# A change to a kernel

A Trainium2 kernel in raw Bass. Each change is traced through the code before it is run; then its result is given, and at the end why.

## The inputs

From the reference program:

~~~python
kernel_name = 'mk_conv_seq_d2_conv_nchw256_r2_a24d8c'
~~~

The reference program's inputs, by name, type and shape:

~~~text
x: float32 [8, 128, 32, 32]
L0_conv_theta_w: float32 [128, 128]
L0_conv_theta_b: float32 [128]
L0_conv_phi_w: float32 [128, 128]
L0_conv_phi_b: float32 [128]
L0_conv_g_w: float32 [128, 128]
L0_conv_g_b: float32 [128]
L0_conv_wz_w: float32 [128, 128]
L0_conv_wz_b: float32 [128]
L0_conv_w: float32 []
L1_conv_Wq: float32 [16, 128]
L1_conv_bq: float32 [16]
L1_conv_Wk: float32 [16, 128]
L1_conv_bk: float32 [16]
L1_conv_Wv: float32 [128, 128]
L1_conv_bv: float32 [128]
L1_conv_gamma: float32 []
L1_conv_Wf: float32 [128, 256]
L1_conv_bf: float32 [128]
~~~

## The kernel

This version passes the check below. Parts that the changes do not touch are left out, as marked.

~~~python
from contextlib import ExitStack
import concourse.bass as bass
from concourse import mybir
B, C, N, CK = 8, 128, 1024, 16
P = 128
HALF = N // 2
TPB = HALF // P
KT = N // P
CPB = 4
ROW = 32
BLOCKS = []
for _i in range(B + 2):
    if _i < B:
        BLOCKS.append((0, _i, 0))
    _between = [(1, _i - 2, 1)] if 0 <= _i - 2 else []
    _second = [(0, _i, 1)] if _i < B else []
    BLOCKS += _second + _between if _i == B - 1 else _between + _second
    if 0 <= _i - 1 < B:
        BLOCKS.append((1, _i - 1, 0))
UNITS = TPB * len(BLOCKS)
PERIOD = 16
LOOP_FROM = 20
LAST_STEP = UNITS + 5
def block_index(layer, b, h):
    return BLOCKS.index((layer, b, h))
def _schedule():
    at = {k: ([], []) for k in range(LAST_STEP)}
    def put(k, when, *groups):
        at[k][when].extend(groups)
    for n in range(4):
        put(n, 1, ("g", 0, n))
    put(5, 0, ("theta", 1, 0))
    put(5, 1, ("theta", 1, 1))
    put(6, 1, ("phi", 1, 0))
    put(7, 0, ("phi", 1, 1))
    put(8, 0, ("y", 0, 0))
    put(7, 1, ("g", 1, 0))
    put(8, 1, ("g", 1, 1))
    put(9, 0, ("g", 1, 2))
    put(9, 1, ("g", 1, 3))
    put(10, 0, ("z", 0, 0))
    put(10, 1, ("setup", 0, 0))
    put(11, 1, ("qk", 0, 0))
    put(12, 0, ("y", 0, 1))
    put(13, 0, ("z", 0, 1))
    put(14, 1, ("qk", 0, 1))
    put(15, 1, ("f", 0, 0))
    put(16, 0, ("theta", 2, 0))
    put(16, 1, ("v", 0, 0))
    put(17, 0, ("theta", 2, 1))
    put(17, 1, ("v", 0, 1))
    put(18, 0, ("phi", 2, 0))
    put(18, 1, ("v", 0, 2))
    put(19, 0, ("phi", 2, 1))
    put(19, 1, ("v", 0, 3))
    for i in range(2, B):
        k = LOOP_FROM + PERIOD * (i - 2)
        put(k, 0, ("y", i - 1, 0))
        put(k, 1, ("f", i - 2, 1))
        put(k + 1, 0, ("g", i, 0))
        put(k + 1, 1, ("z", i - 1, 0))
        put(k + 2, 0, ("g", i, 1))
        put(k + 2, 1, ("y", i - 1, 1))
        put(k + 3, 0, ("g", i, 2))
        put(k + 3, 1, ("g", i, 3))
        put(k + 4, 1, ("z", i - 1, 1))
        if i == B - 1:
            continue
        put(k + 6, 0, ("f", i - 1, 0))
        put(k + 7, 1, ("qk", i - 1, 0))
        put(k + 9, 1, ("qk", i - 1, 1))
        put(k + 11, 0, ("theta", i + 1, 0))
        put(k + 12, 0, ("theta", i + 1, 1))
        put(k + 13, 0, ("phi", i + 1, 0))
        put(k + 14, 0, ("phi", i + 1, 1))
        put(k + 8, 1, ("v", i - 1, 0))
        put(k + 10, 1, ("v", i - 1, 1))
        put(k + 14, 1, ("v", i - 1, 2))
        put(k + 15, 1, ("v", i - 1, 3))
    t = LOOP_FROM + PERIOD * (B - 3)
    put(t + 6, 0, ("f", B - 2, 0))
    put(t + 7, 1, ("qk", B - 2, 0))
    put(t + 8, 1, ("qk", B - 2, 1))
    put(t + 10, 1, ("y", B - 1, 0))
    put(t + 11, 0, ("v", B - 2, 0))
    put(t + 11, 1, ("v", B - 2, 1))
    put(t + 12, 0, ("z", B - 1, 0))
    put(t + 12, 1, ("v", B - 2, 2))
    put(t + 13, 0, ("f", B - 2, 1))
    put(t + 13, 1, ("v", B - 2, 3))
    put(t + 14, 1, ("y", B - 1, 1))
    put(t + 15, 1, ("qk", B - 1, 0))
    put(t + 17, 0, ("z", B - 1, 1))
    put(t + 17, 1, ("f", B - 1, 0))
    put(t + 17, 1, ("r", B - 3, 1))
    put(t + 18, 1, ("qk", B - 1, 1))
    put(t + 19, 1, ("r", B - 2, 0))
    for n in range(4):
        put(t + 20 + n, 1, ("v", B - 1, n))
    put(t + 24, 1, ("r", B - 2, 1))
    put(t + 25, 1, ("f", B - 1, 1))
    put(t + 27, 1, ("r", B - 1, 0))
    put(t + 30, 1, ("r", B - 1, 1))
    return at
SCHEDULE = _schedule()
ORDER = {}
for _k in range(LAST_STEP):
    for _g in SCHEDULE[_k][0] + SCHEDULE[_k][1]:
        ORDER[_g] = len(ORDER)
LATE = [gb for gb in range(len(BLOCKS)) if BLOCKS[gb][0] == 1 and gb <= 24]
TURNED = [gb for gb in range(len(BLOCKS)) if gb not in LATE]
LATE_STEPS = {gb: tuple(TPB * gb + 9 + j for j in range(CPB)) for gb in LATE}
LATE_STEPS[24] = (110, 111, 112, 113)
HURRIED = {0: (6, 6, 7, 7), 1: (10, 10, 11, 11), 24: (114, 114, 115, 115), 27: (116, 116, 117, 117), 30: (126, 126, 127, 127), 31: (128, 128, 130, 131)}
VALUE_STEPS = [HURRIED.get(gb, tuple(TPB * gb + (14 if gb in LATE else 6) + c for c in range(CPB))) for gb in range(len(BLOCKS))]
ASIDE = 24
VALUE_ORDER = sorted(range(len(BLOCKS)), key=lambda gb: VALUE_STEPS[gb])
SIDES = [gb for gb in VALUE_ORDER if gb != ASIDE]
R_STEPS = {TPB * gb + 6: gb for gb in TURNED if BLOCKS[gb][0] == 1 and gb != 27}
R_STEPS[116] = 27
FILLS = []
for _k in range(LAST_STEP):
    FILLS += [("late", gb, j) for gb in LATE for j in range(CPB) if LATE_STEPS[gb][j] == _k]
    if 0 <= _k - 1 < UNITS and (_k - 1) // TPB in TURNED:
        FILLS.append(("turned", _k - 1))
RING = [fill for fill in FILLS if fill[:2] != ("late", ASIDE)]
FULLS = 3
SPLIT_V = {k: (b, n // 2) for k in range(LAST_STEP) for kind, b, n in SCHEDULE[k][0] + SCHEDULE[k][1]
           if kind == "v" and n % 2 == 1}
SPLIT_X = {3: 1, 14: 2, **{LOOP_FROM + PERIOD * (i - 2) + 9: i + 1 for i in range(2, B - 1)}}
FETCH_X = {0: 0, 2: 1, **{LOOP_FROM + PERIOD * (i - 2) + 4: i for i in range(2, B)}}
KEEP_X = {1: 0, 5: 1, **{LOOP_FROM + PERIOD * (i - 2) + (9 if i == B - 1 else 8): i for i in range(2, B)}}
LOAD_X = {0: 1, 6: 2, **{LOOP_FROM + PERIOD * (i - 2) + 7: i + 1 for i in range(2, B - 1)}}
WARM_UP = 9
W_THETA, W_PHI, W_G, W_Z, W_F2, W_F1, W_V, W_Q = range(0, 8 * P, P)
W_K = W_Q + CK
W_COLS = 7 * P + 2 * CK
SPLIT_COLS = 5 * P
def build(nc, x, x_tiles, weights_t, columns, qk_bias, g_bias, gates, out, turned):
    f32, f32r = mybir.dt.float32, mybir.dt.float32r
    ALU, ACT, AX = mybir.AluOpType, mybir.ActivationFunctionType, mybir.AxisListType
    with ExitStack() as ctx:
        def sb(name, shape, dt=f32):
            return ctx.enter_context(nc.sbuf_tensor(name, shape, dt))
        def sem(name):
            return ctx.enter_context(nc.semaphore(name))
        w_all = sb("w_all", [P, W_COLS])
        w_parts = sb("w_parts", [P, 2, SPLIT_COLS], f32r)
        w_hi, w_lo = w_parts[:, 0, :], w_parts[:, 1, :]
        wqk = sb("wqk", [P, 2, 4, CK])
        wqk_hi = sb("wqk_hi", [P, P], f32r)
        wqk_lo = sb("wqk_lo", [P, P], f32r)
        wv = sb("wv", [P, P])
        wv_parts = sb("wv_parts", [P, 2, P], f32r)
        f_bias = sb("f_bias", [P, 1])
        g_bias_rows = sb("g_bias_rows", [P, P])
        col = sb("col", [P, 5])
        qk_b = sb("qk_b", [P, 3])
        gate = sb("gate", [P, 2])
        keep = sb("keep", [P, 2])
        ident = sb("ident", [P, P])
        ones = sb("ones", [P, P])
        ones_r = sb("ones_r", [P, P], f32r)
        warm = sb("warm", [P, 1])
        x_raw = sb("x_raw", [P, N])
        x_hi = sb("x_hi", [P, N], f32r)
        x_lo = sb("x_lo", [P, N], f32r)
        x_keep_0 = sb("x_keep_0", [P, N])
        x_keep = sb("x_keep", [P, N])
        theta_hi = sb("theta_hi", [P, N], f32r)
        theta_lo = sb("theta_lo", [P, N], f32r)
        phi_hi = sb("phi_hi", [P, N], f32r)
        phi_lo = sb("phi_lo", [P, N], f32r)
        proj_full = sb("proj_full", [P, 2, HALF])
        values_full = sb("values_full", [P, N])
        g_hi = sb("g_hi", [P, N], f32r)
        g_lo = sb("g_lo", [P, N], f32r)
        v_hi = sb("v_hi", [P, N], f32r)
        v_lo = sb("v_lo", [P, N], f32r)
        qk_op = [sb("qk_op_0", [P, N], f32r), sb("qk_op_1", [P, N], f32r)]
        k_op = [sb("k_op_0", [P, N], f32r), sb("k_op_1", [P, N], f32r)]
        qk_low = sb("qk_low", [P, HALF], f32r)
        fulls = sb("fulls", [P, FULLS, N])
        pt_hi = sb("pt_hi", [P, 2, KT, HALF], f32r)
        pt_lo = sb("pt_lo", [P, 2, KT, HALF], f32r)
        neg_max = sb("neg_max", [P, 16])
        log_sum = sb("log_sum", [P, 2, TPB])
        shift = sb("shift", [P, 2, TPB])
        shift_parts = sb("shift_parts", [P, 2, 2, 2, 2])
        row_sum = sb("row_sum", [P, 4, TPB])
        r_inv = sb("r_inv", [P, 4, TPB])
        r_hi = sb("r_hi", [P, TPB], f32r)
        r_lo = sb("r_lo", [P, TPB])
        ut = sb("ut", [P, 2, HALF])
        y_full = sb("y_full", [P, HALF])
        y_hi = sb("y_hi", [P, HALF], f32r)
        y_lo = sb("y_lo", [P, HALF], f32r)
        z_full = sb("z_full", [P, HALF])
        z_hi = sb("z_hi", [P, N], f32r)
        z_lo = sb("z_lo", [P, N], f32r)
        f_part = sb("f_part", [P, N])
        o_sb = sb("o_sb", [P, N])
        g_hi_0 = sb("g_hi_0", [P, N], f32r)
        g_lo_0 = sb("g_lo_0", [P, N], f32r)
        diag_hi, diag_lo, r_rows = x_hi[:, 0:HALF], x_lo[:, 0:HALF], proj_full[:, 0, :]
        def theta_of(b):
            return (v_hi, v_lo) if b == 0 else (theta_hi, theta_lo)
        def phi_of(b):
            return (z_hi, z_lo) if b == 0 else (phi_hi, phi_lo)
        def g_of(b):
            return (g_hi_0, g_lo_0) if b == 0 else (g_hi, g_lo)
        def v_of(b):
            return (g_hi, g_lo) if b == B - 1 else (g_hi_0, g_lo_0) if b % 2 else (v_hi, v_lo)
        def f_of(b):
            return x_raw if b == B - 1 else x_keep_0 if b % 2 else f_part
        scores = ctx.enter_context(nc.psum_tensor("scores", [P, 2, N], f32))
        trans = ctx.enter_context(nc.psum_tensor("trans", [P, N], f32))
        accum = ctx.enter_context(nc.psum_tensor("accum", [P, HALF], f32))
        misc = ctx.enter_context(nc.psum_tensor("misc", [P, HALF], f32))
        weights_loaded = sem("weights_loaded")
        rest_loaded = sem("rest_loaded")
        small_loaded = sem("small_loaded")
        x_loaded = sem("x_loaded")
        ident_ready = sem("ident_ready")
        consts_ready = sem("consts_ready")
        w_split = sem("w_split")
        rest_split = sem("rest_split")
        wqk_made = sem("wqk_made")
        wqk_split = sem("wqk_split")
        setup_done = sem("setup_done")
        wv_split = sem("wv_split")
        x_split = sem("x_split")
        x_fetched = sem("x_fetched")
        x_kept = sem("x_kept")
        scores_ready = sem("scores_ready")
        max_ready = sem("max_ready")
        probs_ready = sem("probs_ready")
        trans_ready = sem("trans_ready")
        pt_hi_ready = sem("pt_hi_ready")
        pt_lo_ready = sem("pt_lo_ready")
        pv_done = sem("pv_done")
        accum_drained = sem("accum_drained")
        r_inv_ready = sem("r_inv_ready")
        misc_ready = sem("misc_ready")
        misc_drained = sem("misc_drained")
        qk_hi_ready = sem("qk_hi_ready")
        k_cleared = sem("k_cleared")
        k_copied = [sem("k_copied_0"), sem("k_copied_1")]
        proj_split = sem("proj_split")
        first_ready = sem("first_ready")
        first_hi = sem("first_hi")
        x_first = [sem("x_first_0"), sem("x_first_1")]
        x_first_hi = sem("x_first_hi")
        r_split = sem("r_split")
        keep_made = sem("keep_made")
        diag_ready = sem("diag_ready")
        g_biased = sem("g_biased")
        v_copied = sem("v_copied")
        g_split = sem("g_split")
        v_split = sem("v_split")
        y_split = sem("y_split")
        z_split = sem("z_split")
        last_scaled = sem("last_scaled")
        out_ready = sem("out_ready")
        log_ready = sem("log_ready")
        shift_split = sem("shift_split")
        shift_out = [sem("shift_out_0"), sem("shift_out_1")]
        shift_in = [sem("shift_in_0"), sem("shift_in_1")]
        late_scores_ready = sem("late_scores_ready")
        late_ready = sem("late_ready")
        late_hi_ready = sem("late_hi_ready")
        late_lo_ready = sem("late_lo_ready")
        stored = [sem("stored_0"), sem("stored_1")]
        def units(k):
            return k + 1
        def banks(k, bank):
            return 2 * (TPB * TURNED.index(k // TPB) + k % TPB) + bank + 1
        def late(gb, j):
            return CPB * LATE.index(gb) + j + 1
        def pairs(gb, pair):
            return 2 * LATE.index(gb) + pair + 1
        def sums(gb):
            return TURNED.index(gb) + 1
        def turned_second(gb):
            return sum(1 for n in TURNED if BLOCKS[n][0] == 1 and n <= gb)
        def drained(gb):
            return VALUE_ORDER.index(gb) + 1
        def chunks(gb, c):
            return CPB * VALUE_ORDER.index(gb) + c + 1
        def side(gb):
            return SIDES.index(gb) % 2
        def side_free(engine, gb):
            n = SIDES.index(gb)
            if n >= 2:
                engine.wait_ge(pv_done, chunks(SIDES[n - 2], CPB - 1))
        def pair_tiles(gb, j):
            if gb == ASIDE:
                tiles = ((theta_hi, theta_lo), (phi_hi, phi_lo), (x_hi, x_lo), (g_hi, g_lo))[j]
                return tuple(tile[:, :] for tile in tiles)
            return tuple(pt[:, side(gb), 2 * j:2 * j + 2, :].rearrange("p n q -> p (n q)") for pt in (pt_hi, pt_lo))
        def pair_free(engine, gb, j):
            if gb == ASIDE and j < 2:
                engine.wait_ge(scores_ready, units(TPB * block_index(0, B - 1, 1) + TPB - 1))
            elif gb == ASIDE:
                engine.wait_ge(*((misc_ready, groups(("g", B - 1, 3))) if j == 2 else
                                 (pv_done, chunks(block_index(0, B - 1, 1), CPB - 1))))
            elif j == 0:
                side_free(engine, gb)
        def groups(group):
            return ORDER[group] + 1
        def halves(b, h, each=1):
            return each * (2 * b + h + 1)
        def projection(kind, b, h):
            return 8 * b + 4 * (kind == "phi") + 2 * h + 2
        def cols(h):
            return slice(h * HALF, (h + 1) * HALF)
        def f(ap):
            return ap.bitcast(f32)
        def steps(engine, emit):
            for k in range(LAST_STEP):
                emit(k)
        def full_of(fill):
            if fill[:2] == ("late", ASIDE):
                return x_raw[:, :] if fill[2] % 2 else proj_full[:, :, :].rearrange("p h n -> p (h n)")
            return fulls[:, RING.index(fill) % FULLS, :]
# ... lines 326 to 339 left out
        def late_fills(k):
            return [(gb, j) for gb in LATE for j in range(CPB) if LATE_STEPS[gb][j] == k]
        def slot(gb):
            layer, _, h = BLOCKS[gb]
            return 2 * layer + h
        def last_result(pair):
            return scores[:, 0, pair * HALF:pair * HALF + 2 * P]
        def last_cols(pair):
            return slice(HALF + pair * 2 * P, HALF + (pair + 1) * 2 * P)
        def drained_block(k):
            ended = [gb for gb in range(len(BLOCKS)) if VALUE_STEPS[gb][-1] == k - 1]
            return ended[0] if ended else None
        def quarter_free(engine, kind, b, h):
            if kind == "g" and b == 1:
                engine.wait_ge(g_split, halves(0, h, 2))
            elif kind == "g" and b > 1:
                engine.wait_ge(v_split, halves(b - 2, h, 2))
            elif kind == "v" and b < B - 1:
                engine.wait_ge(g_split, halves(b + 1, h, 2))
            elif kind == "v":
                engine.wait_ge(v_split, halves(b - 1, h, 2))
        def value_quarter(quarter):
            full = values_full[:, :].rearrange("p (q n c) -> p q n c", q=4, n=2)
            main, cross = (misc[:, :].rearrange("p (n s c) -> p n s c", n=2, s=2)[:, :, s, :] for s in (0, 1))
            return full[:, quarter, :, :], main, cross
        def summed_block(k):
            gb, off = divmod(k - 5, TPB)
            return gb if off == 0 and gb in TURNED else None
        block = ctx.enter_context(nc.Block())
        @block.sync
        def _(sp):
            for h in range(2):
                sp.dma_start(x_raw[:, cols(h)], x_tiles[0, :, cols(h)]).then_inc(x_first[h], 16)
            sp.dma_start(col[:, :], columns).then_inc(small_loaded, 16)
            sp.dma_start(qk_b[:, :], qk_bias).then_inc(small_loaded, 16)
            sp.dma_start(gate[:, :], gates.partition_broadcast(P)).then_inc(small_loaded, 16)
            sp.dma_start(g_bias_rows[:, :], g_bias.partition_broadcast(P)).then_inc(small_loaded, 16)
            sp.dma_start(w_all[:, 2 * P:W_COLS], weights_t[:, 2 * P:W_COLS]).then_inc(rest_loaded, 16)
            def emit(k):
                if k in LOAD_X:
                    b = LOAD_X[k]
                    sp.wait_ge(x_split, 2 * b)
                    sp.dma_start(x_raw[:, :], x_tiles[b]).then_inc(x_loaded, 16)
                if k in FETCH_X:
                    b = FETCH_X[k]
                    if b == 1:
                        sp.wait_ge(x_fetched, 16)
                    if b >= 2:
                        sp.wait_ge(misc_drained, groups(("z", b - 1, 1)))
                    dst = x_keep_0 if b == 0 else x_keep
                    sp.dma_start(dst[:, :], x[b]).then_inc(x_fetched, 16)
                for kind, b, h in SCHEDULE[k][0] + SCHEDULE[k][1]:
                    if kind == "qk":
                        both, keys = qk_op[b % 2], k_op[b % 2]
                        if b == 0 or b == 1:
                            sp.wait_ge(k_cleared, 4)
                        sp.wait_ge(misc_drained, groups((kind, b, h)))
                        sp.dma_start(f(keys[0:3 * CK, cols(h)]), f(both[4 * CK:7 * CK, cols(h)])).then_inc(k_copied[h], 16)
                for gb in LATE:
                    _, b, h = BLOCKS[gb]
                    rows = turned[b, h]
                    for pair in range(2):
                        if k == TPB * gb + 3 + 2 * pair:
                            sp.wait_ge(shift_split, 3 * pairs(gb, pair))
                            sp.dma_start(rows[pair].rearrange("r t p -> p (r t)"), shift_parts[:, h, pair, :, :].rearrange("p r t -> p (r t)"),
                                         allow_slow_non_contiguous=True).then_inc(shift_out[pair], 16)
                    if k == TPB * gb + 7:
                        for pair in range(2):
                            sp.wait_ge(shift_out[pair], 16 * (LATE.index(gb) + 1))
                        sp.dma_start(f(qk_op[b % 2][3 * CK:3 * CK + 2, cols(h)]).rearrange("r (q c) -> r q c", q=2),
                                     rows.rearrange("q r t p -> r q (t p)")).then_inc(shift_in[h], 16)
                gb = drained_block(k)
                if gb in LATE:
                    _, b, h = BLOCKS[gb]
                    sp.wait_ge(accum_drained, drained(gb))
                    sp.dma_start(out[b, :, cols(h)], o_sb[:, cols(h)]).then_inc(stored[h], 16)
                elif gb is not None and BLOCKS[gb][0] == 1:
                    _, b, h = BLOCKS[gb]
                    sp.wait_ge(out_ready, turned_second(gb))
                    if gb < len(BLOCKS) - 1:
                        sp.dma_start(out[b, :, cols(h)], o_sb[:, cols(h)]).then_inc(stored[h], 16)
                    else:
                        sp.dma_start(out[b, :, last_cols(0)], o_sb[:, last_cols(0)]).then_inc(stored[h], 16)
                        sp.wait_ge(out_ready, turned_second(gb) + 1)
                        sp.dma_start(out[b, :, last_cols(1)], o_sb[:, last_cols(1)]).then_inc(stored[h], 16)
            steps(sp, emit)
            sp.wait_ge(stored[0], 16 * B)
            sp.wait_ge(stored[1], 16 * (B + 1))
        @block.tensor
        def _(pe):
            def three(dst, hi_l, lo_l, hi_r, lo_r):
                nc.tensor.matmul(dst, hi_l, hi_r, start=True, stop=False)
                nc.tensor.matmul(dst, hi_l, lo_r, start=False, stop=False)
                return nc.tensor.matmul(dst, lo_l, hi_r, start=False, stop=True)
            def unit_scores(k):
                layer, b, h = BLOCKS[k // TPB]
                t = k % TPB
                if k >= 2:
                    pe.wait_ge(probs_ready, units(k - 2))
                if t == 0 and layer == 0:
                    pe.wait_ge(proj_split, projection("phi", b, 0))
                if t == 0 and layer == 1:
                    pe.wait_ge(misc_drained, groups(("qk", b, 1)))
                    pe.wait_ge(k_cleared, 4)
                    for half in range(2):
                        pe.wait_ge(k_copied[half], 16 * (b + 1))
                for half in range(2):
                    if t == 0 and layer == 0 and half == 1:
                        pe.wait_ge(proj_split, projection("phi", b, 1))
                    dst = scores[:, k % 2, cols(half)]
                    if layer == 0:
                        queries = slice((TPB * h + t) * P, (TPB * h + t + 1) * P)
                        (t_hi, t_lo), (p_hi, p_lo) = theta_of(b), phi_of(b)
                        last = three(dst, t_hi[:, queries], t_lo[:, queries], p_hi[:, cols(half)], p_lo[:, cols(half)])
                    else:
                        q0 = h * HALF + t * P
                        last = nc.tensor.matmul(dst, qk_op[b % 2][:, q0:q0 + P], k_op[b % 2][:, cols(half)],
                                                start=True, stop=True)
                last.then_inc(scores_ready, 1)
            def trans_free(fill, bank):
                n = FILLS.index(fill) - 1
                if n >= 0 and FILLS[n][0] == "turned":
                    pe.wait_ge(pt_lo_ready, banks(FILLS[n][1], bank))
                elif n >= 0 and bank == 0:
                    pe.wait_ge(late_ready, late(*FILLS[n][1:]))
            def unit_transposes(k):
                pe.wait_ge(probs_ready, units(k))
                full = full_of(("turned", k))
                for bank in range(2):
                    trans_free(("turned", k), bank)
                    for n in range(4 * bank, 4 * bank + 4):
                        last = nc.tensor.transpose(trans[:, n * P:(n + 1) * P], full[:, n * P:(n + 1) * P],
                                                   ident[:, :])
                    last.then_inc(trans_ready, 1)
            def late_scores(gb, j):
                _, b, h = BLOCKS[gb]
                pe.wait_ge(shift_in[h], 16 * (b + 1))
                for bank in range(2):
                    trans_free(("late", gb, j), bank)
                    tile = slice((2 * j + bank) * P, (2 * j + bank + 1) * P)
                    last = nc.tensor.matmul(trans[:, cols(bank)], k_op[b % 2][:, tile], qk_op[b % 2][:, cols(h)],
                                            start=True, stop=True)
                last.then_inc(late_scores_ready, 1)
            def value_chunk(gb, c):
                layer, b, h = BLOCKS[gb]
                hi, lo = g_of(b) if layer == 0 else v_of(b)
                last_block = gb == len(BLOCKS) - 1
                if gb in LATE:
                    pe.wait_ge(late_lo_ready, late(gb, c))
                if c == 0:
                    if gb in TURNED and not last_block:
                        pe.wait_ge(pt_lo_ready, banks(TPB * gb + TPB - 1, 1))
                    pe.wait_ge(g_split if layer == 0 else v_split, halves(b, 1, 2))
                    if drained(gb) > 1 and not last_block:
                        pe.wait_ge(accum_drained, drained(gb) - 1)
                tiles, queries = range(2 * c, 2 * c + 2), slice(0, HALF)
                if last_block:
                    pair, part = divmod(c, 2)
                    pe.wait_ge(pt_lo_ready, banks(TPB * gb + 2 * pair + 1, part))
                    tiles, queries = range(4 * part, 4 * part + 4), slice(pair * 2 * P, (pair + 1) * 2 * P)
                dst = last_result(pair) if last_block else accum[:, :]
                for n in tiles:
                    tile = slice(n * P, (n + 1) * P)
                    if gb == ASIDE:
                        p_hi, p_lo = (part[:, cols(n % 2)] for part in pair_tiles(gb, n // 2))
                    else:
                        p_hi, p_lo = pt_hi[:, side(gb), n, queries], pt_lo[:, side(gb), n, queries]
                    nc.tensor.matmul(dst, hi[:, tile], p_hi, start=(n == 0), stop=False)
                    nc.tensor.matmul(dst, hi[:, tile], p_lo, start=False, stop=False)
                    last = nc.tensor.matmul(dst, lo[:, tile], p_hi, start=False, stop=(n == KT - 1))
                last.then_inc(pv_done, 1)
            def small(group):
                kind, b, h = group
                if ORDER[group]:
                    pe.wait_ge(misc_drained, ORDER[group])
                if kind in ("theta", "phi"):
                    w0 = W_THETA if kind == "theta" else W_PHI
                    pe.wait_ge(x_split, 2 * (b + 1))
                    last = three(misc[:, :], w_hi[:, w0:w0 + P], w_lo[:, w0:w0 + P], x_hi[:, cols(h)], x_lo[:, cols(h)])
                elif kind in ("g", "v"):
                    if kind == "g":
                        pe.wait_ge(x_split, 2 * (b + 1))
                        m_hi, m_lo, w = x_hi, x_lo, w_parts[:, :, W_G:W_G + P]
                    else:
                        if (b, h) == (0, 0):
                            pe.wait_ge(wv_split, 2)
                        pe.wait_ge(z_split, halves(b, h // 2, 2))
                        m_hi, m_lo, w = z_hi, z_lo, wv_parts[:, :, :]
                    for n in range(2):
                        tile = slice((2 * h + n) * P, (2 * h + n + 1) * P)
                        c0 = 2 * n * P
                        nc.tensor.matmul(misc[:, c0:c0 + 2 * P], m_hi[:, tile], w, start=True, stop=False)
                        last = nc.tensor.matmul(misc[:, c0:c0 + P], m_lo[:, tile], w[:, 0, :], start=False, stop=True)
                elif kind == "y":
                    pe.wait_ge(accum_drained, drained(block_index(0, b, h)))
                    for n in range(4):
                        last = nc.tensor.transpose(misc[:, n * P:(n + 1) * P], ut[:, h, n * P:(n + 1) * P], ident[:, :])
                elif kind == "z":
                    pe.wait_ge(y_split, halves(b, h, 2))
                    last = three(misc[:, :], w_hi[:, W_Z:W_Z + P], w_lo[:, W_Z:W_Z + P], y_hi[:, :], y_lo[:, :])
                elif kind == "qk":
                    if (b, h) == (0, 0):
                        pe.wait_ge(wqk_split, 2)
                    pe.wait_ge(z_split, halves(b, h, 2))
                    last = three(misc[:, :], wqk_hi[:, :], wqk_lo[:, :], z_hi[:, cols(h)], z_lo[:, cols(h)])
                elif kind == "f":
                    last = three(misc[:, :], w_hi[:, W_F2:W_F2 + P], w_lo[:, W_F2:W_F2 + P],
                                 z_hi[:, cols(h)], z_lo[:, cols(h)])
                elif kind == "r":
                    pe.wait_ge(diag_ready, 2 * turned_second(block_index(1, b, h)))
                    nc.tensor.matmul(misc[:, :], ones_r[:, :], diag_hi, start=True, stop=False)
                    last = nc.tensor.matmul(misc[:, :], ones_r[:, :], diag_lo, start=False, stop=True)
                else:
                    pe.wait_ge(consts_ready, 4)
                    nc.tensor.matmul(misc[:, 0:P], w_all[:, W_V:W_V + P], w_all[:, W_F1:W_F1 + P], start=True, stop=True)
                    last = nc.tensor.matmul(misc[:, P:P + 1], w_all[:, W_F1:W_F1 + P], col[:, 3:4],
                                            start=True, stop=True)
                last.then_inc(misc_ready, 1)
            pe.wait_ge(consts_ready, 2)
            for _ in range(WARM_UP):
                nc.tensor.matmul(misc[:, :], ones_r[:, :], ones_r[:, :].unsqueeze(1).broadcast_to([P, 4, P]),
                                 start=True, stop=True)
            pe.wait_ge(w_split, 2)
            for h in range(2):
                pe.wait_ge(x_split, h + 1)
                for i, w0 in enumerate((W_THETA, W_PHI)):
                    three(scores[:, i, cols(h)], w_hi[:, w0:w0 + P], w_lo[:, w0:w0 + P],
                          x_hi[:, cols(h)], x_lo[:, cols(h)]).then_inc(first_ready, 1)
            def emit(k):
                if 0 <= k < UNITS:
                    unit_scores(k)
                if k == 0:
                    pe.wait_ge(rest_split, 2)
                    pe.wait_ge(ident_ready, 2)
                before, after = SCHEDULE[k]
                for group in before:
                    small(group)
                chunks_now = [(gb, c) for gb in range(len(BLOCKS)) for c in range(CPB) if VALUE_STEPS[gb][c] == k]
                turns = 0 <= k - 1 < UNITS and (k - 1) // TPB in TURNED
                for gb, c in chunks_now:
                    value_chunk(gb, c)
                if turns and late_fills(k):
                    for gb, j in late_fills(k):
                        late_scores(gb, j)
                    for group in after:
                        small(group)
                    unit_transposes(k - 1)
                    return
                if turns and not chunks_now:
                    unit_transposes(k - 1)
                for group in after:
                    small(group)
                for gb, j in late_fills(k):
                    late_scores(gb, j)
                if turns and chunks_now:
                    unit_transposes(k - 1)
            steps(pe, emit)
        @block.scalar
        def _(act):
            act.dma_start(w_all[:, 0:2 * P], weights_t[:, 0:2 * P]).then_inc(weights_loaded, 16)
            act.wait_ge(consts_ready, 1)
            nc.scalar.preload_act_table_set("natural_log_exp_and_others")
            nc.scalar.activation(warm[:, :], ones[:, 0:1], ACT.Exp)
            for h in range(2):
                act.wait_ge(x_first[h], 16)
                nc.scalar.activation(x_hi[:, cols(h)], x_raw[:, cols(h)], ACT.Copy).then_inc(x_first_hi, 1)
            act.wait_ge(small_loaded, 64)
            for n, (h, i) in enumerate(((0, 0), (0, 1), (1, 0), (1, 1))):
                act.wait_ge(first_ready, n + 1)
                hi, _ = theta_of(0) if i == 0 else phi_of(0)
                nc.scalar.activation(hi[:, cols(h)], scores[:, i, cols(h)], ACT.Identity,
                                     bias=col[:, i:i + 1]).then_inc(first_hi, 1)
            def unit_exp(k):
                gb, t = divmod(k, TPB)
                act.wait_ge(max_ready, units(k))
                if t == 0:
                    before = [n for n in range(gb) if slot(n) == slot(gb)]
                    if before and before[-1] in TURNED:
                        act.wait_ge(r_inv_ready, sums(before[-1]))
                    elif before:
                        act.wait_ge(log_ready, pairs(before[-1], 1))
                if gb in TURNED:
                    full_free(act, ("turned", k))
                    result = full_of(("turned", k))
                else:
                    result = scores[:, k % 2, :]
                nc.scalar.activation(result, scores[:, k % 2, :], ACT.Exp, bias=neg_max[:, k % 16:k % 16 + 1],
                                     accum_out=row_sum[:, slot(gb), t:t + 1]).then_inc(probs_ready, 1)
            def pair_log(gb, pair):
                at = slice(2 * pair, 2 * pair + 2)
                act.wait_ge(probs_ready, units(TPB * gb + 2 * pair + 1))
                if pairs(gb, pair) > 4:
                    act.wait_ge(shift_split, 3 * (pairs(gb, pair) - 4))
                nc.scalar.activation(log_sum[:, BLOCKS[gb][2], at], row_sum[:, slot(gb), at], ACT.Ln).then_inc(log_ready, 1)
            def unit_hi(k):
                gb, t = divmod(k, TPB)
                for bank in range(2):
                    act.wait_ge(trans_ready, banks(k, bank))
                    if t == 0 and bank == 0:
                        side_free(act, gb)
                    nc.scalar.activation(pt_hi[:, side(gb), 4 * bank:4 * bank + 4, t * P:(t + 1) * P],
                                         trans[:, cols(bank)].rearrange("p (n q) -> p n q", n=4),
                                         ACT.Copy).then_inc(pt_hi_ready, 1)
            def late_exp(gb, j):
                act.wait_ge(late_scores_ready, late(gb, j))
                full_free(act, ("late", gb, j))
                nc.scalar.activation(full_of(("late", gb, j)), trans[:, :], ACT.Exp).then_inc(late_ready, 1)
            def small(group):
                kind, b, h = group
                if kind not in ("theta", "phi", "v", "qk", "f", "r"):
                    return
                act.wait_ge(misc_ready, groups(group))
                if kind == "v":
                    quarter, main, _ = value_quarter(h)
                    if h % 2 == 0:
                        quarter_free(act, kind, b, h // 2)
                    nc.scalar.activation(quarter, main, ACT.Copy).then_inc(v_copied, 1)
                    return
                if kind in ("theta", "phi"):
                    c = 0 if kind == "theta" else 1
                    if projection(kind, b, h) > 4:
                        act.wait_ge(proj_split, projection(kind, b, h) - 4)
                    nc.scalar.activation(proj_full[:, h, :], misc[:, :], ACT.Identity,
                                         bias=col[:, c:c + 1]).then_inc(misc_drained, 1)
                elif kind == "qk":
                    nc.scalar.activation(qk_low[:, :], misc[:, :], ACT.Identity, scale=qk_b[:, 1:2],
                                         bias=qk_b[:, 2:3]).then_inc(qk_hi_ready, 1)
                elif kind == "f":
                    if b > 1 and b != B - 1:
                        act.wait_ge(accum_drained, drained(block_index(1, b - 2, h)))
                    if (b, h) == (0, 0):
                        act.wait_ge(setup_done, 1)
                    nc.scalar.activation(f_of(b)[:, cols(h)], misc[:, :], ACT.Identity,
                                         bias=f_bias[:, :]).then_inc(misc_drained, 1)
                else:
                    if (b, h) == (5, 1):
                        act.wait_ge(late_lo_ready, late(ASIDE, CPB - 1))
                    nc.scalar.activation(r_rows, misc[:, :], ACT.Copy).then_inc(misc_drained, 1)
            def keep_x(b):
                act.wait_ge(x_fetched, 16 * (b + 1))
                dst = x_keep_0 if b == 0 else x_keep
                nc.scalar.activation(dst[:, :], dst[:, :], ACT.Identity, scale=keep[:, 0:1],
                                     bias=keep[:, 1:2]).then_inc(x_kept, 1)
            def emit(k):
                gb = drained_block(k)
                if gb is not None and BLOCKS[gb][0] == 0:
                    _, b, h = BLOCKS[gb]
                    act.wait_ge(pv_done, chunks(gb, CPB - 1))
                    if b > 0:
                        act.wait_ge(misc_ready, groups(("y", b - 1, h)))
                    nc.scalar.activation(ut[:, h, :], accum[:, :], ACT.Copy).then_inc(accum_drained, 1)
                before, after = SCHEDULE[k]
                for gb, j in late_fills(k - 1):
                    if gb != ASIDE:
                        late_exp(gb, j)
                if 0 <= k - 2 < UNITS and (k - 2) // TPB in TURNED:
                    unit_hi(k - 2)
                first = bool(before and after and before[0][0] == "phi" and (k - 1) // TPB in LATE)
                if first:
                    for group in before:
                        small(group)
                if 0 <= k - 1 < UNITS:
                    unit_exp(k - 1)
                    gb, t = divmod(k - 1, TPB)
                    if gb in LATE and t % 2:
                        pair_log(gb, t // 2)
                if not first:
                    for group in before:
                        small(group)
                for gb, j in late_fills(k):
                    if gb == ASIDE:
                        late_exp(gb, j)
                for group in after:
                    small(group)
                if k in KEEP_X:
                    if k == 1:
                        act.wait_ge(keep_made, 2)
                    keep_x(KEEP_X[k])
            steps(act, emit)
        @block.vector
        def _(dve):
            nc.vector.memset(ones[:, :], 1.0).then_inc(consts_ready, 1)
            nc.vector.memset(ones_r[:, :].bitcast(f32), 1.0).then_inc(consts_ready, 1)
            nc.vector.memset(wqk[:, :, :, :], 0.0).then_inc(wqk_made, 1)
            dve.wait_ge(weights_loaded, 16)
            nc.vector.tensor_copy(w_hi[:, 0:2 * P], w_all[:, 0:2 * P]).then_inc(w_split, 1)
            dve.wait_ge(w_split, 1)
            nc.vector.tensor_tensor(w_lo[:, 0:2 * P], w_all[:, 0:2 * P], f(w_hi[:, 0:2 * P]),
                                    ALU.subtract).then_inc(w_split, 1)
            for h in range(2):
                dve.wait_ge(x_first_hi, h + 1)
                nc.vector.tensor_tensor(x_lo[:, cols(h)], x_raw[:, cols(h)], f(x_hi[:, cols(h)]),
# ... lines 732 to 754 left out
            def unit_max(k):
                dve.wait_ge(scores_ready, units(k))
                if k >= 16:
                    gb = k // TPB - 4
                    if gb in LATE:
                        dve.wait_ge(shift_split, 3 * pairs(gb, 1))
                    dve.wait_ge(probs_ready, units(k - 16))
                nc.vector.tensor_reduce(neg_max[:, k % 16:k % 16 + 1], scores[:, k % 2, :], AX.X, ALU.max,
                                        negate=True).then_inc(max_ready, 1)
            def unit_lo(k):
                gb, t = divmod(k, TPB)
                for bank in range(2):
                    dve.wait_ge(pt_hi_ready, banks(k, bank))
                    if t == 0 and bank == 0:
                        side_free(dve, gb)
                    at = (slice(None), side(gb), slice(4 * bank, 4 * bank + 4), slice(t * P, (t + 1) * P))
                    nc.vector.tensor_tensor(pt_lo[at], trans[:, cols(bank)].rearrange("p (n q) -> p n q", n=4),
                                            f(pt_hi[at]), ALU.subtract).then_inc(pt_lo_ready, 1)
            def late_lo(gb, j):
                dve.wait_ge(late_hi_ready, late(gb, j))
                pair_free(dve, gb, j)
                hi, lo = pair_tiles(gb, j)
                nc.vector.tensor_tensor(lo, full_of(("late", gb, j)), f(hi), ALU.subtract).then_inc(late_lo_ready, 1)
            def small(group):
# ... lines 779 to 781 left out
                if kind == "qk":
                    dve.wait_ge(qk_hi_ready, halves(b, h))
                    nc.vector.scalar_tensor_tensor(qk_op[b % 2][:, cols(h)], misc[:, :], qk_b[:, 0:1], f(qk_low[:, :]),
                                                   ALU.add, ALU.subtract).then_inc(misc_drained, 1)
# ... lines 786 to 799 left out
                elif kind == "y":
                    if 2 * b + h:
                        dve.wait_ge(y_split, halves(b, h, 2) - 2)
                    gb = block_index(0, b, h)
                    dve.wait_ge(r_inv_ready, sums(gb))
# ... lines 805 to 807 left out
                elif kind == "z":
                    if 2 * b + h:
                        dve.wait_ge(z_split, halves(b, h, 2) - 2)
                    dve.wait_ge(x_kept, b + 1)
                    keep_of = x_keep_0 if b == 0 else x_keep
# ... lines 813 to 874 left out
        def _(pool):
            nc.gpsimd.memset(ident[:, :], 0.0).then_inc(ident_ready, 1)
            def round_to(hi, full):
                return nc.gpsimd.tensor_copy(hi, full)
            def split_x(b):
                pool.wait_ge(x_loaded, 16 * b)
                pool.wait_ge(misc_ready, groups(("g", b - 1, 3)))
                round_to(x_hi[:, :], x_raw[:, :]).then_inc(x_split, 1)
                pool.wait_ge(x_split, 2 * b + 1)
                nc.gpsimd.tensor_tensor(x_lo[:, :], x_raw[:, :], f(x_hi[:, :]), ALU.subtract).then_inc(x_split, 1)
            def parts(full, hi, lo, done, count):
                round_to(hi, full).then_inc(done, 1)
                pool.wait_ge(done, count - 1)
                nc.gpsimd.tensor_tensor(lo, full, f(hi), ALU.subtract).then_inc(done, 1)
            def small(group):
# ... lines 890 to 901 left out
                if kind == "g":
                    if b > 1:
                        pool.wait_ge(pv_done, chunks(block_index(0, b - 1, 1), CPB - 1))
                    hi, lo = g_of(b)
                    parts(values_full[:, cols(h)], hi[:, cols(h)], lo[:, cols(h)], g_split, halves(b, h, 2))
                elif kind == "y":
                    if 2 * b + h:
                        last = ("z", b, 0) if h else ("z", b - 1, 1)
                        pool.wait_ge(misc_ready, groups(last))
                    parts(y_full[:, :], y_hi[:, :], y_lo[:, :], y_split, halves(b, h, 2))
                else:
                    if b > 0:
                        readers = [(kind, b - 1, h) for kind in ("qk", "f")] + [("v", b - 1, 2 * h + 1)]
                        last = max(readers, key=ORDER.get)
                        pool.wait_ge(misc_ready, groups(last))
                    parts(z_full[:, :], z_hi[:, cols(h)], z_lo[:, cols(h)], z_split, halves(b, h, 2))
            def split_v(b, h):
                pool.wait_ge(misc_drained, groups(("v", b, 2 * h + 1)))
                if b > 0:
                    last = (0, 0, 1) if b == 1 else (0, b, 1) if b == B - 1 else (1, b - 2, 1)
                    pool.wait_ge(pv_done, chunks(block_index(*last), CPB - 1))
                hi, lo = v_of(b)
                parts(values_full[:, cols(h)], hi[:, cols(h)], lo[:, cols(h)], v_split, halves(b, h, 2))
            def split_shift(gb, pair):
                at, n = slice(2 * pair, 2 * pair + 2), 3 * pairs(gb, pair)
# ... lines 927 to 937 left out
            def late_hi(gb, j):
                pool.wait_ge(late_ready, late(gb, j))
                pair_free(pool, gb, j)
                hi, _ = pair_tiles(gb, j)
                nc.gpsimd.tensor_copy(hi, full_of(("late", gb, j))).then_inc(late_hi_ready, 1)
# ... lines 943 to 997 left out
def kernel(x, L0_conv_theta_w, L0_conv_theta_b, L0_conv_phi_w, L0_conv_phi_b, L0_conv_g_w, L0_conv_g_b,
# ... lines 999 to 1003 left out
    def a(v):
        return np.asarray(v)
# ... lines 1006 to 1026 left out
    args = [nc.dram_tensor(f"{name}_dram", v.shape, mybir.dt.from_np(v.dtype), kind="ExternalInput").ap()
            for name, v in arrays.items()]
    out = nc.dram_tensor("out_dram", (B, C, N), mybir.dt.float32, kind="ExternalOutput").ap()
    turned = nc.dram_tensor("turned", (B, 2, 2, 2, 2, P), mybir.dt.float32, kind="Internal").ap()
# ... lines 1031 to 1034 left out
~~~

## The check

Each version is built for the chip and then run in the instruction-level simulator with its race detector on. The run must end, and the outputs must be finite and agree with the reference within bounds. A version can fail by a data race, a semaphore race, a deadlock, NaN or inf, wrong values, a read of memory that it has not written, or a refusal by the build. The simulator fills memory that was never written with NaN and refuses most reads of bytes that still belong to an earlier tile.

## Change 1, to the kernel above

~~~diff
--- before.py
+++ after.py
@@ -60,10 +60,10 @@
         put(k + 1, 0, ("g", i, 0))
         put(k + 1, 1, ("z", i - 1, 0))
         put(k + 2, 0, ("g", i, 1))
-        put(k + 2, 1, ("y", i - 1, 1))
+        put(k + (4 if i == 2 else 2), 1, ("y", i - 1, 1))
         put(k + 3, 0, ("g", i, 2))
         put(k + 3, 1, ("g", i, 3))
-        put(k + 4, 1, ("z", i - 1, 1))
+        put(k + 6 if i == 2 else k + 4, 1, ("z", i - 1, 1))
         if i == B - 1:
             continue
         put(k + 6, 0, ("f", i - 1, 0))
@@ -111,7 +111,7 @@
 TURNED = [gb for gb in range(len(BLOCKS)) if gb not in LATE]
 LATE_STEPS = {gb: tuple(TPB * gb + 9 + j for j in range(CPB)) for gb in LATE}
 LATE_STEPS[24] = (110, 111, 112, 113)
-HURRIED = {0: (6, 6, 7, 7), 1: (10, 10, 11, 11), 24: (114, 114, 115, 115), 27: (116, 116, 117, 117), 30: (126, 126, 127, 127), 31: (128, 128, 130, 131)}
+HURRIED = {0: (6, 6, 7, 7), 1: (10, 10, 11, 11), 3: (18, 20, 22, 23), 24: (114, 114, 115, 115), 27: (116, 116, 117, 117), 30: (126, 126, 127, 127), 31: (128, 128, 130, 131)}
 VALUE_STEPS = [HURRIED.get(gb, tuple(TPB * gb + (14 if gb in LATE else 6) + c for c in range(CPB))) for gb in range(len(BLOCKS))]
 ASIDE = 24
 VALUE_ORDER = sorted(range(len(BLOCKS)), key=lambda gb: VALUE_STEPS[gb])
~~~

### Trace

1. Hunks.
   - Hunk 1: for i == 2 only (k = 20), `y(1,1)` moves from step 22 to 24 and `z(1,1)` from 24 to 26, both "after". This renumbers `ORDER` and touches misc, `y_*`, `z_*` and x_keep timing.
   - Hunk 2: gb 3 gets chunk steps (18, 20, 22, 23) in place of 18..21. This touches accum, side 1 of `pt_hi`/`pt_lo`, `pv_done` and `accum_drained`.

2. Block numbers. i=0 gives gb 0, 1. i=1 gives gb 2 = (0,1,0), 3 = (0,1,1), 4 = (1,0,0). i=2 gives 5 = (0,2,0), 6 = (1,0,1), 7 = (0,2,1), 8 = (1,1,0). So gb 3 feeds `y(1,1)`. `VALUE_ORDER` around it: gb 2 (14..17), gb 3 (18..23), gb 5 (26..29), gb 4 (30..33). Order and `SIDES` are unchanged, and no other chunk falls inside 18..23, so accum is not shared mid-group and `chunks` counts stay monotone.

3. Is accum drained in time? `VALUE_STEPS[gb][-1] == k - 1` now gives k = 24. ScalarE waits `chunks(3,3)`, copies to `ut[:, 1, :]`, and increments `accum_drained`. TensorE's y(1,1) at 24 waits `drained(block_index(0, b, h))`. TensorE issued chunk (3,3) at 23, so neither wait is circular. gb 5 chunk 0 at 26 waits `accum_drained, drained(gb) - 1`, which is gb 3. Closed.

4. P tiles of gb 3. Side 1 is next written by gb 4's late fills (from step 25), gated by `side_free` on `chunks(3, 3)`. gb 5 uses side 0, gated on gb 2. Reads at 22 and 23 are covered.

5. New `ORDER`: g(2,0), z(1,0), g(2,1), g(2,2), g(2,3), y(1,1), f(1,0), z(1,1), qk(1,0). TensorE emits before-groups then after-groups, so it matches. `pe.wait_ge(misc_drained, ORDER[group])` serialises misc, and increments from different engines remain ordered through that chain.

6. Does GpSimd stall circularly? Its g split waits `chunks(block_index(0, b - 1, 1), CPB - 1)`, gb 3's last chunk. That chunk is now TensorE step 23, while g(2,1) stands at 22. What TensorE needs to reach it:
   - step 22: z(1,0) drained, and transposes of unit 21;
   - step 23: g(2,1) drained, before `value_chunk`.

   The quarter guard for g(2,·) is `v_split, halves(b - 2, h, 2)`, from batch 0's splits at steps 17 and 19. z(1,0) needs y(1,0)'s split, scheduled earlier. The drains do not need the stalled g split. Gb 4's late fills begin only at 25. The GpSimd and VectorE step order inside `emit` is left out; the printed dependencies show no cycle.

7. TensorE's branch changes. Step 21 has no chunk now, so `unit_transposes(20)` precedes z(1,0). It waits for probability 20, made at ScalarE step 21 from scores 20 and max 20; neither needs z(1,0). Step 22 now has a chunk, so transposes follow it; that chunk waits for nothing new. `FILLS` order does not depend on chunks, so trans keeps its sequence.

8. y(1,1). GpSimd waits `misc_ready` for z(1,0) before rewriting `y_hi`; z(1,0) precedes. `r_inv` of slot 1 is next summed for gb 7 (units 28..31), at 33, after y at 24. `ut[:, 1]` is next rewritten at gb 7's drain, guarded by y(1,1). Closed.

9. z(1,1) at 26. It waits `y_split, halves(b, h, 2)`. The GpSimd readers to clear are qk(0,1), f(0,1) and v(0,3), all by step 20. f(1,0) now precedes it, reading `z_hi` cols 0, which are split after z(1,0), and writing x_keep_0. z(1,1) reads x_keep, so there is no conflict. qk(1,1) at 29 waits for z(1,1)'s split.

10. The sync queue: `FETCH_X` at 24 waits `misc_drained, groups(("z", b - 1, 1))`, now met at step 26. Could z(1,1) need a later sync DMA? Gb 4's shift DMAs are at 19, 21 and 23, ahead in the queue, so `late_scores` at 25 is served. The next sync work is at 27. `keep_x(2)` on ScalarE at 28 waits `x_fetched` 48; the fetch needs only z(1,1)'s VectorE drain. No cycle, and x_keep is overwritten only after its last reader.

11. Could z(1,1) beside gb 4's late fills deadlock VectorE and GpSimd? Fill (4,0) from 25 is exponentiated at 26; fill (4,1) follows z on TensorE at 26 and is exponentiated at 27. z(2,0) at 37 stands one step behind fill (6,3) of 36 likewise, so a one-step lag already occurs. The internal order lies in left-out `emit` lines, so a small doubt remains.

12. Weighing: each moved consumer stays behind its producer, and every reuse keeps a wait tied to `ORDER` or `chunks`. The riskiest access is the early GpSimd g split against gb 3's later reads of `g_hi`; `pool.wait_ge(pv_done, ...)` closes it without a visible cycle. A pass is forecast, with deadlock as the residual risk.

Verdict before the run: it passes the check (chance of passing: 85 in 100).

### Result

The version failed with a data race.

~~~text
RaceCondition: Single-core race (core 0)
READ(z_hi) without proper synchronization with prior op WRITE(z_hi) which is Pool instruction #64, but this READ is only synchronized with Pool instructions through #63.
Prior Instruction I-6696 :  PL TensorCopy wait:S[misc_ready]>=24 out=[dt.float32r@z_hi_set:[[1024, 128], [1, 512]]] in=[dt.float32@z_full_set:[[512, 128], [1, 512]]]  update:S[z_split]++1
Current Instruction I-972 :  PE Matmult wait:S[misc_drained]>=36 out=[dt.float32@misc_set:[[512, 128], [1, 512]]] in=[dt.float32r@z_hi_set:[[1024, 128], [1, 512]], dt.float32r@w_parts_set+512:[[1280, 128], [1, 128]]] start_tensor_calc=True stop_tensor_calc=False tile_size=(128, 128) tile_position=(0, 0) 
~~~

## Trying a fix

The message's read is a TensorE matmul on columns 0 to 511 of `z_hi`, with weights at 512, which is `W_F2`; its wait for `misc_drained` 36 makes it `f(1,0)`. The write waits `misc_ready` 24, `v(0,1)`'s number, so it is the `z_hi` half of `z(1,0)`'s split. Hunk 1 moved `z(1,1)` to step 26 as an after-group, behind the before-group `f(1,0)`. Until then `z(1,1)` ran first, and its `y_split` wait covered GpSimd's earlier `z(1,0)` split. `f` has no `z_split` wait, and the misc chain counts drains of PSUM, not the split. A wait on `z_split` must cover both increments, `halves(1, 0, 2)`, that is 6. A wait in the `f` branch serves this and keeps the new schedule. `qk` and `v` already wait.

~~~diff
--- before.py
+++ after.py
@@ -544,4 +544,5 @@
                     last = three(misc[:, :], wqk_hi[:, :], wqk_lo[:, :], z_hi[:, cols(h)], z_lo[:, cols(h)])
                 elif kind == "f":
+                    pe.wait_ge(z_split, halves(b, h, 2))
                     last = three(misc[:, :], w_hi[:, W_F2:W_F2 + P], w_lo[:, W_F2:W_F2 + P],
                                  z_hi[:, cols(h)], z_lo[:, cols(h)])
~~~

The wait orders `f(1,0)` after both `z_hi` and `z_lo` of its half. It should not close a cycle: that split needs `z(1,0)` drained and `v(0,1)` issued, both earlier on TensorE. Later `z_split` increments follow a VectorE wait for the preceding ones, so the count has no semaphore race. The other `f` groups already follow their splits. The residual risk is a second ordering lost by the moves, or a deadlock in the left-out `emit` order; a pass is likely. Chance of passing: 87 in 100.

The patched version passed the check.

The pass confirms that the missing order was `f(1,0)` behind `z(1,0)`'s split; that is a cure, though the patched version was not run on a chip. Both hunks stay, and the other `f` groups were already ordered. The cause's "its `y_split` wait covered GpSimd's earlier `z(1,0)` split" guesses at left-out GpSimd `emit` lines; the printed cover is VectorE's `z_split` wait. No run tested hunk 2 alone.

## Why change 1 failed

The printed protection before the change lay in another engine. VectorE drains `z(1,1)` after `dve.wait_ge(z_split, halves(b, h, 2) - 2)`, which is 8 - 2 = 6 and so the end of the `z(1,0)` split. TensorE's `misc_drained` wait for `f(1,0)` carried that order on, because `z(1,1)` stood in front.

With `y(1,1)` in front instead, the last drain counted is one that waits on `y_split` and `r_inv_ready`. The `misc_drained` chain no longer implies a finished split.

The Trainium skill's architecture page gives the deciding rule: engines run in parallel and are ordered only by semaphores. A chip is exposed too: TensorE may read old or half-written z and spoil `x_keep_0`, where `f_of(1)` puts the result; the failing version was not run on one.

The trace in hindsight. Step 9 went wrong: "f(1,0) now precedes it, reading `z_hi` cols 0, which are split after z(1,0)". It noticed the new order but took the split as finished, naming no wait by TensorE. The `f` branch held only the `three(...)` call, while `qk` and `v` each wait on `z_split`. Both are printed.

Step 5 listed the new order correctly, and what it says of misc holds, but it did not ask what data order the chain still carries. Step 12's "each moved consumer stays behind its producer" missed that `f(1,0)` did not move: a neighbour it relied on did. Its riskiest access, the g split, has its own printed `pv_done` wait. The deadlock doubt of step 11 did not come about: the patched version keeps both hunks and ran to the end.

To carry over. When a schedule change moves a group past another that did not move, check what the overtaking or overtaken group's waits had carried for the unmoved one. For each operand that another engine writes, find an order that reaches the producer's last write: the group's own semaphore wait, an earlier wait on the same engine, or a chain of waits through other engines.
